# A change to a kernel

A Trainium2 kernel in raw Bass. Each change is traced through the code before it is run; then its result is given, and at the end why.

## The inputs

The reference program's inputs, by name, type and shape:

~~~text
L0_attn_a_x: float32 [2, 512, 256]
L0_attn_a_block_values: float32 [128, 64, 64, 16]
L0_attn_a_cols: int32 [128]
L0_attn_a_rows: int32 [128]
L0_attn_b_Wq: float32 [2048, 256]
L0_attn_b_Wk: float32 [512, 256]
L0_attn_b_Wv: float32 [512, 256]
L0_attn_b_Wo: float32 [256, 2048]
L0_attn_b_q_scale: float32 [128]
L0_attn_b_k_scale: float32 [128]
L0_ffn_gate_w: float32 [16, 256]
L0_ffn_w13: float32 [16, 352, 256]
L0_ffn_w2: float32 [16, 256, 176]
L0_ffn_sw13: float32 [704, 256]
L0_ffn_sw2: float32 [256, 352]
~~~

## The kernel

This version passes the check below. Parts that the changes do not touch are left out, as marked.

~~~python
from contextlib import ExitStack
import concourse.bass as bass
from concourse import mybir
F32 = mybir.dt.float32
F32R = mybir.dt.float32r
BF16 = mybir.dt.bfloat16
I32 = mybir.dt.int32
ALU = mybir.AluOpType
ACT = mybir.ActivationFunctionType
AX_X = mybir.AxisListType.X
P = 128
B, C, D = 2, 512, 256
NT = B * C // P
GC = C // P
KH = D // P
# ... lines 16 to 20 left out
OB, DB, RING = 8, 8, 6
NE, EI, TOPK = 16, 176, 6
# ... lines 23 to 27 left out
HALF = B * C // 2
HT = NT // 2
NH, NKV, HD = 16, 4, 128
REP = NH // NKV
NU = B * REP
NQ = C // P
POFF = [P * (j * (j + 1) // 2) for j in range(NQ + 1)]
TOFF = [P * sum(NQ - i for i in range(k)) for k in range(NQ + 1)]
FIRST_COLS = 2 * SHARED[0] + NE
FIRST_W2 = KH * FIRST_COLS
LN_EPS = 1e-5
QK_EPS = 1e-6
MASKED = -1e30
# ... lines 41 to 72 stand in the diff
    s = {n: cm(f"{tag}_{n}") for n in ("xt_ready", "xt_hi_done", "xt_lo_done")}
    def low_half(v, half):
        for kh in range(KH):
            b = half * KH + kh
            v.wait_ge(s["xt_hi_done"], b + 1)
            dst = slice(half * HALF, half * HALF + HALF)
            v.tensor_tensor(xt_lo[:, kh, dst], banks[b][:], xt_hi[:, kh, dst].bitcast(F32),
# ... lines 80 to 95 stand in the diff
        for b in range(halves[0] * KH, halves[-1] * KH + KH):
            half, kh = divmod(b, KH)
            a.wait_ge(s["xt_ready"], b + 1)
            a.activation(xt_hi[:, kh, half * HALF:half * HALF + HALF], banks[b][:], ACT.Copy)\
             .then_inc(s["xt_hi_done"], 1)
    return xt_hi, xt_lo, s["xt_hi_done"], s["xt_lo_done"], dict(first_half=first_half, low_half=low_half, tensor=tensor, scalar=scalar)
def first_ffn_weights(tag, cm, pm, prefetched):
    hi, lo, raw = pm["first_hi"][:], pm["first_lo"][:], pm["first_w"][:, 0:FIRST_W2]
    hi_done, lo_done = cm(f"{tag}_w13_hi_done"), cm(f"{tag}_w13_lo_done")
# ... lines 105 to 107 left out
    def low(g):
        g.wait_ge(hi_done, 1)
        g.tensor_tensor(lo, raw, hi.bitcast(F32), ALU.subtract).then_inc(lo_done, 1)
    return dict(round=round_high, low=low, hi=hi, lo=lo, hi_done=hi_done, lo_done=lo_done)
def conv_phase(nc, cm, pm, ps, ins, following, prefetch, first_weights):
    with ExitStack() as ctx:
# ... lines 114 to 116 left out
        DROW = ND * BS
# ... lines 118 to 120 left out
        xn = [shared[:, b * DB * DROW:b * DB * DROW + GC * D].rearrange("p (n t) -> p n t", n=GC) for b in range(B)]
# ... lines 122 to 146 left out
        stats, moments = sb("stats", [P, NT, 6], F32), sb("moments", [P, NT, 2], F32)
        var_eps, rstd = sb("var_eps", [P, NT], F32), sb("rstd", [P, NT], F32)
# ... lines 149 to 159 left out
        BANKS = 4
# ... lines 161 to 164 left out
        FIRST_BLOCKS = 14
# ... lines 166 to 181 left out
        def sync(sp):
# ... lines 183 to 186 left out
            def input_half(b):
                part = slice(b * GC, (b + 1) * GC)
                sp.dma_start(X[:, part, :].rearrange("p n t -> p (n t)"),
                             ins["x_tiles"][:, b * GC * D:(b + 1) * GC * D]).then_inc(x_in[b], 16)
            sp.dma_start(colrow[:, 0:1], ins["cols"].rearrange("(n a) -> n a", a=1)).then_inc(s["cr_in"], 16)
# ... lines 192 to 194 left out
            sp.dma_start(line[:, 0, :], ins["cols"].rearrange("(a n) -> a n", a=1)).then_inc(s["line_in"], 16)
# ... lines 196 to 204 left out
        def scalar(a):
            def round_input(i):
                if i == 0:
                    a.wait_ge(s["pads_ready"], 2)
                a.wait_ge(s["xn_ready"], GC * (i // 4 + 1))
                dst, src = copies(i)
                a.activation(dst(xc_hi), src, ACT.Copy).then_inc(s["xc_hi_done"], 1)
            def round_banks(st, banks=range(SB)):
# ... lines 213 to 215 left out
                for q in banks:
                    a.wait_ge(s["summed"], st * SB + q + 1)
                    sums, cols = ps[q % BANKS][:].rearrange("p (w o) -> p w o", o=OB), slice(q * OB, (q + 1) * OB)
                    a.activation(full[slot][:, :, cols], sums[:, NLOW:NW, :], ACT.Copy)
                    a.activation(ws_hi[slot][:, :, cols], sums[:, 0:NLOW, :], ACT.Copy).then_inc(s["ws_hi_done"], 1)
# ... lines 221 to 237 left out
            a.wait_ge(s["added"], 2 + 2 * NBLK)
# ... lines 239 to 243 left out
        def gpsimd(g):
            g.iota(pair_iota[:], pattern=[[NW // 2, 2], [NCB // 2, 2], [NCB, NCB // 2], [1, NCB // 2]], base=0,
                   channel_multiplier=0).then_inc(s["iota_done"], 1)
            g.memset(pm["minus_half"][:], -0.5).then_inc(s["const_done"], 1)
            g.memset(pm["ident"][:], 0.0).then_inc(s["const_done"], 1)
# ... lines 249 to 258 left out
            def clear_sums(parts):
                for q in parts:
# ... lines 261 to 263 left out
            for b in range(B):
                part = slice(b * GC, (b + 1) * GC)
                g.wait_ge(s["var_ready"], b + 1)
                g.tensor_tensor(rstd[:, part], var_eps[:, part], pm["minus_half"][:, part], ALU.pow)\
                 .then_inc(s["rstd_ready"], 1)
            g.wait_ge(s["xn_ready"], NT)
            clear_sums(range(3, ZEROED))
            g.wait_ge(s["rstd_ready"], B)
            for d in range(NDC):
                if d in (1, 2):
                    g.wait_ge(s["xc_lo_done"], 4 * d)
                if d >= 3:
                    g.wait_ge(s["added"], 2 + 2 * DB * (d - 2))
# ... lines 277 to 282 stand in the diff
            dst = X[:].rearrange("p (b g) t -> p g b t", b=B)[:, r]
            v.tensor_tensor(dst, dst, ps[4 + r][:].rearrange("p (b t) -> p b t", b=B), ALU.add)\
             .then_inc(s["x_added"], 1)
            v.wait_ge(s["x_added"], n + 1)
            following["statistics"](v, [following["order"].index(b * GC + r) for b in range(B)])
        def vector(v):
# ... lines 289 to 295 left out
            v.scalar_tensor_tensor(out=pair[:], in0=colrow_f[:, 0:1], scalar=float(NCB), in1=colrow_f[:, 1:2],
                                   op0=ALU.mult, op1=ALU.add).then_inc(s["pair_part"], 1)
# ... lines 298 to 320 left out
            def add_block(i, pairs):
# ... lines 322 to 324 left out
                for k in range(2):
# ... lines 326 to 328 left out
                    add = v.tensor_tensor(dst, dst, src, ALU.add)
                    add._wait_ge(s["added"], i * 2 + k + 1)
                    add.then_inc(s["added"], 1)
            def statistics(b):
                v.wait_ge(x_in[b], 16)
                for n in range(b * GC, (b + 1) * GC):
                    v.bn_stats(stats[:, n, :], X[:, n, :]).then_inc(s["stats_done"], 1)
            def variances(b):
                for n in range(b * GC, (b + 1) * GC):
                    v.wait_ge(s["stats_done"], n + 1)
                    v.bn_aggr(moments[:, n, :], stats[:, n, :]).then_inc(s["moments_done"], 1)
                v.wait_ge(s["moments_done"], (b + 1) * GC)
                part = slice(b * GC, (b + 1) * GC)
                v.tensor_scalar(var_eps[:, part], moments[:, part, 1], LN_EPS, None, ALU.add)                 .then_inc(s["var_ready"], 1)
            def normalize(b):
                v.wait_ge(s["rstd_ready"], b + 1)
                for n in range(b * GC, (b + 1) * GC):
                    v.tensor_scalar(xn[b][:, n - b * GC, :], X[:, n, :], moments[:, n, 0:1], rstd[:, n:n + 1],
                                    ALU.subtract, ALU.mult).then_inc(s["xn_ready"], 1)
# ... lines 348 to 358 left out
            v.scalar_tensor_tensor(out=line_sum[:], in0=line_f[:, 0, :], scalar=float(NCB // 2), in1=line_f[:, 1, :],
                                   op0=ALU.mult, op1=ALU.add).then_inc(s["cr_conv"], 1)
# ... lines 361 to 365 left out
            v.tensor_tensor(line_sum[:], line_sum[:], line_high[:, 0, :], ALU.add).then_inc(s["cr_conv"], 1)
            normalize(0)
            v.wait_ge(s["cr_conv"], 7)
            v.tensor_tensor(line_pair[:], line_sum[:], line_high[:, 1, :], ALU.add).then_inc(s["cr_conv"], 1)
# ... lines 370 to 381 left out
            v.sem_inc(s["added"], 2)
            v.wait_ge(s["cr_conv"], 8)
            pairs = load_pairs(0)
# ... lines 385 to 389 left out
            for i in range(2, FIRST_BLOCKS):
                add_block(i, pairs if i < DB else more)
            done, pairs = FIRST_BLOCKS, more
            for st in range(2, NPE):
                for q in range(SB):
                    low_banks(st, range(q, q + 1))
                    end = done + BANK_BLOCKS[st - 2][q]
                    edge = -(-done // DB) * DB
                    more = load_pairs(edge // DB) if edge < end else pairs
                    for i in range(done, end):
                        add_block(i, pairs if i < edge else more)
                    done, pairs = end, more
            for r in range(GC // 2):
                for st in range(NPE, NST):
                    low_sums(st, r)
            for n in range(2):
                add_rows(v, n)
# ... lines 407 to 412 stand in the diff
                for n in steps:
                    t.matmul(ps[4 + n % GC][:], zeros[:, 0:P], zeros[:], start=n < GC, stop=False)
# ... lines 415 to 429 left out
            def products(st, c, r, half=None):
                w, tap = pair_index(c, 2 * r), st * 2
                batch = slice(0, B) if half is None else slice(half, half + 1)
                bank = ps[4 + r][:, batch.start * D:batch.stop * D]
                hi, lo = (x[:, c, batch, bass.ds(tap, D)] for x in (xc_hi, xc_lo))
                w_hi, w_lo = (x[slot_of(st)][:, w:w + 2, :].rearrange("p c o -> p (c o)") for x in (ws_hi, ws_lo))
                for lhs, rhs in ((w_hi, hi), (w_lo, hi), (w_hi, lo)):
                    t.matmul(bank, lhs, rhs, start=False, stop=False)
# ... lines 438 to 467 left out
            def convolve_added():
                for st in range(NPE, NST):
                    convolve_piece(st, 0)
                    with t.If(flag != 0):
                        t.wait_ge(s["added"], 2 + 2 * NBLK)
# ... lines 473 to 493 left out
            for q in range(SB):
# ... lines 495 to 498 left out
                if q >= SB // 2:
                    for c, r in LOW_PAIRS[2 * q - SB:2 * q - SB + 2]:
                        products(0, c, r, 0)
            t.wait_ge(s["xc_lo_done"], 4 * B)
            for c, r in LOW_PAIRS:
                products(0, c, r, 1)
            finish_products(0)
            for st in range(2, NPE):
                sum_and_convolve(st, LAST_PACE if st == NPE - 1 else PACE)
            convolve_last_banks()
# ... lines 509 to 515 stand in the diff
    kv_hi, kv_lo = (pm["held"][:, 2 * nq + i * nkv:2 * nq + (i + 1) * nkv].rearrange("p (k f) -> p k f", k=KH)
                    for i in range(2))
    s = {n: cm(f"qkv_{n}") for n in ("w_in", "wq_hi_done", "wq_lo_done", "wkv_hi_done", "wkv_lo_done")}
    def views(raw):
        both = raw[:].rearrange("p (k f) -> p k f", k=KH)
        return both[:, :, 0:REP * HD], both[:, :, REP * HD:(REP + 2) * HD]
# ... lines 522 to 528 left out
    def low_q(p, raw, g):
        p.wait_ge(s["wq_hi_done"], g + 1)
        p.tensor_tensor(q_lo, views(raw)[0], q_hi.bitcast(F32), ALU.subtract).then_inc(s["wq_lo_done"], 1)
    return dict(parts=(q_hi, q_lo, kv_hi, kv_lo), s=s, round_kv=round_kv, round_q=round_q, low_kv=low_kv, low_q=low_q)
# ... lines 533 to 539 stand in the diff
        w_hi = [sb(f"w_hi{i}", [P, WC + D], F32R) for i in range(2)]
        w_lo = [sb(f"w_lo{i}", [P, WC + D], F32R) for i in range(2)]
        act = [sb(f"act{i}", [P, HALF], F32) for i in range(2)]
# ... lines 543 to 548 left out
        gate_rows = sb("gate_rows", [P, B * C], F32)
        table = pm["spare"]
        qkv_raw = sb("qkv_raw", [P, KH * (REP + 2) * HD], F32) if qkv is not None else None
# ... lines 552 to 570 left out
        pg, pu, py = ps[0:4:2], ps[1:4:2], ps[4:8]
        order = factors["order"]
        closed = closing[0] + closing[1]
        A, LAST = NTILE - 2, NTILE - 1
# ... lines 575 to 577 left out
        def sync(sp):
# ... lines 579 to 598 left out
            if out is not None:
                for n, q in enumerate(closed):
                    sp.wait_ge(s["x_added"], n + 1)
# ... lines 602 to 605 left out
        def gate_up_weights(m, slot, rows, gu, k):
            out_rows = rows
            if isinstance(m, int) and m == 0:
                first = k * FIRST_COLS + gu * (rows + NE)
                out_rows = rows + NE if gu == 0 else rows
            else:
                first = (k * 2 + gu) * rows
# ... lines 613 to 623 left out
        def scalar(a):
# ... lines 625 to 636 left out
            def silu(n, half, rows, reuse, part=None):
                cols, _ = columns(part)
# ... lines 639 to 641 left out
                a.activation(act[half][0:rows, cols], pg[half][0:rows, cols], ACT.Silu).then_inc(s["act_done"], 1)
            def round_h(n, half, slot, rows, reuse, part=None):
                cols, k = columns(part)
# ... lines 645 to 647 left out
                a.activation(h_hi[slot][0:rows, cols], h_f[half][0:rows, cols], ACT.Copy).then_inc(s["h_hi_done"], 1)
# ... lines 649 to 652 left out
            def round_last():
                a.wait_ge(s["last_w_in"], 32)
                for cols in (slice(0, WC), slice(WC, WC + D)):
                    a.activation(last_hi[:, cols], last_raw[:, cols], ACT.Copy).then_inc(s["last_hi_done"], 1)
            def tile(m, par, u0, next_use, rows, next_rows, opened=False):
                if not opened:
                    silu(2 * m, 0, rows, not isinstance(m, int) or m >= 1)
                if not opened:
                    round_w13(m + 1, 1 - par, next_use, next_rows, not isinstance(m, int) or m >= 1)
                if isinstance(m, int) and m == NSH - 1:
                    round_last()
                round_h(2 * m, 0, u0, rows, not isinstance(m, int) or m >= 2)
                round_w2(m, par, rows, not isinstance(m, int) or m >= 2)
                if isinstance(m, int) and m == 0:
                    copy_logits(1)
                silu(2 * m + 1, 1, rows, not isinstance(m, int) or m >= 1)
                if isinstance(m, int) and m == NSH - 1:
                    a.wait_ge(s["gate_t"], TOKEN_WEIGHTS + 1)
                    a.activation(gate_rows[:, 0:HALF], pg[0][:], ACT.Copy).then_inc(s["gate_rows_ready"], 1)
# ... lines 672 to 680 stand in the diff
                if m == 1:
                    a.wait_ge(s["gate_v"], SHIFTED)
                    a.activation(lexp[:], lsh[:], ACT.Exp).then_inc(s["gate_a"], 1)
# ... lines 684 to 693 left out
            if qkv is not None:
# ... lines 695 to 707 left out
        def gpsimd(g):
# ... lines 709 to 724 left out
            def scale_set(n, half, st, part=None):
                cols, k = columns(part)
                gates = in_set(gate_rows[:], st)
                g.wait_ge(s["act_done"], n + 1 + k)
                if part is None:
                    dst, src = (x[half][:].rearrange("p (a c) -> p a c", a=2) for x in (scaled, act))
                else:
                    dst, src, gates = scaled[half][:, cols], act[half][:, cols], gates[:, part]
                g.tensor_tensor(dst, src, gates, ALU.mult).then_inc(s["scaled_done"], 1)
            def low_last():
                for k, cols in enumerate((slice(0, WC), slice(WC, WC + D))):
                    g.wait_ge(s["last_hi_done"], k + 1)
                    g.tensor_tensor(last_lo[:, cols], last_raw[:, cols], last_hi[:, cols].bitcast(F32), ALU.subtract)\
                     .then_inc(s["last_lo_done"], 1)
            def tile(m, par, routed, rows, next_rows):
                if routed:
                    scale(2 * m, 0)
                low_w13(m + 1, 1 - par, next_rows)
                low_w2(m, par, rows)
# ... lines 744 to 750 stand in the diff
            low_last()
            g.wait_ge(s["gate_rows_ready"], 2)
            with g.Fori(0, NRT // 2 - 1) as i:
# ... lines 754 to 759 left out
            if following is not None:
                qkv["low_q"](g, qkv_raw, 0)
            scale_set(n + 2, 0, 1)
            if following is not None:
# ... lines 764 to 766 left out
            if following is not None:
                following["powers"](g, 0)
        def tiles_of(n):
            return range(order[2 * closed[n]], order[2 * closed[n]] + 2)
        def add_tokens(v, n):
            q = closed[n]
            v.wait_ge(s["y_ready"], n + 1)
            dst = X[:, order[2 * q]:order[2 * q] + 2, :].rearrange("p t d -> p (t d)")
            v.tensor_tensor(dst, dst, py[q][:], ALU.add).then_inc(s["x_added"], 1)
        def last_tokens(v):
            for n in (2, 3):
                add_tokens(v, n)
            for n in (2, 3):
# ... lines 780 to 786 stand in the diff
                return x[:].unsqueeze(2).to_broadcast([P, NT, n])
            def gate_shift():
                v.wait_ge(s["gate_t"], LOGITS + 1)
# ... lines 790 to 793 left out
            def gate_softmax():
                v.wait_ge(s["gate_a"], EXPONENTS)
                v.tensor_reduce(lsum[:], lexp[:], AX_X, ALU.add).then_inc(step, 1)
# ... lines 797 to 813 left out
            def gate_weights():
                v.wait_ge(step, 7 + 2 * NT)
                v.tensor_reduce(ssum[:], sel[:], AX_X, ALU.add).then_inc(step, 1)
                v.wait_ge(step, 8 + 2 * NT)
                v.tensor_scalar(ssum[:], ssum[:], 1e-20, None, ALU.add).then_inc(step, 1)
# ... lines 819 to 825 left out
            def hidden(n, half, rows, routed, part=None):
                cols, k = columns(part)
# ... lines 828 to 838 left out
            def low_hidden(n, half, slot, rows, part=None):
                cols, k = columns(part)
                v.wait_ge(s["h_hi_done"], n + 1 + k)
                v.wait_ge(s["h_ready"], n + 1 + k)
                v.tensor_tensor(h_lo[slot][0:rows, cols], h_f[half][0:rows, cols],
                                h_hi[slot][0:rows, cols].bitcast(F32), ALU.subtract).then_inc(s["h_lo_done"], 1)
# ... lines 845 to 871 left out
            if following is not None:
                for q in range(2):
                    v.wait_ge(s["x_added"], q + 1)
# ... lines 875 to 885 left out
        def tensor(t):
# ... lines 887 to 892 left out
            def gate_weights():
                t.wait_ge(s["comb_ready"], 1)
                t.wait_ge(s["h_ready"], 2 * NSH - 1)
                for half, bank in enumerate((pg[0], pu[0])):
                    for j in range(4):
                        mm = t.transpose(bank[:, j * P:(j + 1) * P],
                                         comb[:, 4 * half + j, :, :].rearrange("p r e -> p (r e)"), pm["ident"][:])
                    mm.then_inc(s["gate_t"], 1)
            def gate_up(n, half, m, slot, rows, reuse):
# ... lines 902 to 905 left out
                if isinstance(n, int) and n == 2:
                    t.wait_ge(s["gate_a"], LOGITS_COPIED + 1)
                tok = slice(half * HALF, (half + 1) * HALF)
                products = []
                for gu in range(2):
                    out_rows = gate_up_weights(m, slot, rows, gu, 0)[0]
                    vhi, vlo = ([gate_up_weights(m, slot, rows, gu, k)[1][part] for k in range(KH)] for part in range(2))
                    steps = [(w[k], xt_hi[:, k, tok]) for k in range(KH) for w in (vhi, vlo)]
                    steps += [(vhi[k], xt_lo[:, k, tok]) for k in range(KH)]
                    products += [(gu, q, out_rows, w, x) for q, (w, x) in enumerate(steps)]
                new_half = isinstance(n, int) and n < 2
# ... lines 917 to 922 stand in the diff
                        if q < 2 * KH and q % 2 == 0:
                            t.wait_ge(xt_hi_done, KH * n + q // 2 + 1)
                        elif q >= 2 * KH:
                            t.wait_ge(xt_done, KH * n + q - 2 * KH + 1)
                    mm = t.matmul((pg, pu)[gu][half][0:out_rows, :], w, x, start=q == 0, stop=q == 3 * KH - 1)
                mm.then_inc(s["gu_ready"], 1)
            def down(n, half, m, slot, hslot, rows, first):
# ... lines 930 to 933 left out
                for j in range(4):
                    tok = slice(j * P, (j + 1) * P)
                    bank = py[2 * half + j // 2][:, (j % 2) * D:(j % 2 + 1) * D]
                    trio = ((h_hi, vhi), (h_lo, vhi), (h_hi, vlo))
                    for q, (h, w) in enumerate(trio):
                        mm = t.matmul(bank, h[hslot][0:rows, tok], w, start=first and q == 0 and j % 2 == 0,
                                      stop=False, skip_group_check=True)
                mm.then_inc(s["down_done"], 1)
            def gate_up_set(n, half, weights, st):
                t.wait_ge(s["h_ready"], n - 1)
                whi, wlo = weights
                for gu in range(2):
                    vhi, vlo = ([x[:, (k * 2 + gu) * P:(k * 2 + gu + 1) * P] for k in range(KH)] for x in (whi, wlo))
                    steps = [(w[k], in_set(xt_hi[:, k, :], st)) for k in range(KH) for w in (vhi, vlo)]
                    steps += [(vhi[k], in_set(xt_lo[:, k, :], st)) for k in range(KH)]
                    for q, (w, x) in enumerate(steps):
                        mm = t.matmul((pg, pu)[gu][half][:], w, x, start=q == 0, stop=q == 3 * KH - 1)
                mm.then_inc(s["gu_ready"], 1)
            def down_set(hslot, weights, pairs, last):
                whi, wlo = (x[:, WC:WC + D] for x in weights)
                for p, q in pairs:
                    for j in range(2):
                        tok = slice((2 * p + j) * P, (2 * p + j + 1) * P)
                        for k, (h, w) in enumerate(((h_hi, whi), (h_lo, whi), (h_hi, wlo))):
                            mm = t.matmul(py[q][:, j * D:(j + 1) * D], h[hslot][:, tok], w, start=False,
                                          stop=last and k == 2, skip_group_check=True)
                    if last:
                        mm.then_inc(s["y_ready"], 1)
# ... lines 962 to 969 stand in the diff
                    gate_weights()
                if n >= 2:
# ... lines 972 to 979 left out
            before, at, last = ((w_hi[(A - 1) % 2], w_lo[(A - 1) % 2]), (w_hi[A % 2], w_lo[A % 2]), (last_hi, last_lo))
# ... lines 981 to 983 left out
            gate_up_set(n, 0, at, 0)
# ... lines 985 to 991 left out
            gate_up_set(n + 2, 0, at, 1)
            t.wait_ge(s["w2_lo_done"], A + 1)
            t.wait_ge(s["h_lo_done"], n + 1)
            down_set(2, at, list(enumerate(closing[0])), False)
            t.wait_ge(s["h_lo_done"], n + 2)
            down_set(3, last, list(enumerate(closing[0])), True)
# ... lines 998 to 1001 left out
            down_set(4, at, list(enumerate(closing[1])), False)
            for part in range(2):
                t.wait_ge(s["h_lo_done"], n + 4 + part)
# ... lines 1005 to 1015 stand in the diff
        wq_hi, wq_lo, wkv_hi, wkv_lo = qkv["parts"]
        oraw = sb("oraw", [P, REP * D], F32)
# ... lines 1018 to 1021 left out
        ksq = sb("ksq", [P, NT, HD], F32)
        kn = sb("kn", [P, NT, HD], F32)
        kt_hi, kt_lo = sb("kt_hi", [P, B, C], F32R), sb("kt_lo", [P, B, C], F32R)
        v_hi, v_lo = sb("v_hi", [P, NT, HD], F32R), sb("v_lo", [P, NT, HD], F32R)
        qt_hi, qt_lo = sb("qt_hi", [P, 2, C], F32R), sb("qt_lo", [P, 2, C], F32R)
        qsq = sb("qsq", [P, 2, C], F32)
# ... lines 1028 to 1040 left out
        S_BANK = ((0, 0), (0, P), (1, 0), (2, 0))
        QSUM_COL = 3 * P
        Q_BANK, T_BANK, O_BANK = 3, 4, 7
# ... lines 1044 to 1058 left out
        def sync(sp):
# ... lines 1060 to 1064 left out
            with sp.Fori(1, NKV) as g:
                sp.wait_ge(s["wq_lo_done"], g)
# ... lines 1067 to 1069 left out
        def scalar(a):
# ... lines 1071 to 1073 left out
            def square_keys(g, banks):
                for q in banks:
                    a.wait_ge(s["kv_ready"], g * 4 + (q + 1))
# ... lines 1077 to 1081 left out
            def round_values(g, banks=range(4)):
                for q in banks:
                    kv = kv_bank(g, q)[:].rearrange("p (t f) -> p t f", t=2)
                    a.activation(v_hi[:, 2 * q:2 * q + 2, :], kv[:, :, HD:2 * HD], ACT.Copy).then_inc(s["v_hi_done"], 1)
            def query(g, u):
                a.wait_ge(s["q_ready"], g * NU + (u + 1))
                a.activation(qsq[:, u % 2, :], ps[Q_BANK][:], ACT.Square).then_inc(s["qsq_done"], 1)
                a.activation(qt_hi[:, u % 2, :], ps[Q_BANK][:], ACT.Copy).then_inc(s["qt_hi_done"], 1)
# ... lines 1090 to 1099 left out
            def group_steps(g, ks, last):
                for k in ks:
                    score, turn, value, ahead = steps_of(k)
                    if score is not None:
                        sl = score % 2
                        for j in reversed(range(NQ)):
# ... lines 1106 to 1109 left out
                            bank, col = S_BANK[j]
# ... lines 1111 to 1128 left out
                    if k == 1:
                        a.wait_ge(s["o_in"], g * 16 + 16)
                        a.wait_ge(s["acc_free"], g * 4 + 4)
# ... lines 1132 to 1162 left out
        def gpsimd(p):
# ... lines 1164 to 1167 left out
                    p.tensor_tensor(krs[:, part], ksum_eps[:, part], pm["minus_half"][:, part], ALU.pow)\
# ... lines 1169 to 1171 left out
                p.tensor_tensor(qrs[:, u % 2, :], qsum[:, u % 2, :], pm["minus_half"][:, 0:NQ], ALU.pow)\
# ... lines 1173 to 1175 left out
            def low_output_weights(g, part):
                p.wait_ge(s["wo_hi_done"], g + 1)
                heads = slice(part * REP // 2, (part + 1) * REP // 2)
                cols = slice(heads.start * D, heads.stop * D)
# ... lines 1180 to 1195 left out
            factors["powers"](p, 1)
            key_factors(0, (0,))
            query_factor(0, 0)
            key_factors(0, (1,))
            with p.Fori(0, NKV - 1) as g:
                group(g, False)
# ... lines 1202 to 1207 stand in the diff
            v.tensor_tensor(dst, dst, ps[Y_BANKS[last][q]][:], ALU.add).then_inc(s["acc_free"], 1)
        def last_output(v):
            add_output(v, NKV - 1, 3, True)
            v.wait_ge(s["acc_free"], 4 * NKV + 4)
            following["statistics"](v, range(NT - 2, NT))
        def vector(v):
            def key_sums(g, b):
                v.wait_ge(s["ksum_done"], g * NT + NQ * (b + 1))
                part = slice(b * NQ, (b + 1) * NQ)
                v.tensor_scalar(ksum_eps[:, part], ksum[:, part], 1.0 / HD, QK_EPS, ALU.mult, ALU.add)\
# ... lines 1218 to 1265 left out
            def maxima(g, u, tiles):
                sl = u % 2
                for j in tiles:
                    bank, col = S_BANK[j]
# ... lines 1270 to 1286 left out
            def group_steps(g, ks, pending):
                for k in ks:
                    score, turn, value, ahead = steps_of(k)
                    first = opening(g) and k == 0
# ... lines 1291 to 1329 left out
            def group(g, last):
# ... lines 1331 to 1343 left out
                if last:
                    v.wait_ge(s["acc_free"], g * 4 + 6)
                    following["statistics"](v, range(HT))
                    following["variances"](v, 0)
                add_output(v, g, 2, last)
                if not last:
                    query_sum(g + 1, 0)
                    group_steps(g + 1, (0, 1), True)
# ... lines 1352 to 1359 stand in the diff
            key_sums(0, 0)
            ln["low_half"](v, 1)
            normal_keys(0, 0)
# ... lines 1363 to 1368 left out
            with v.Fori(0, NKV - 1) as g:
                v.wait_ge(s["acc_free"], g * 4 + 4)
                group(g, False)
            v.wait_ge(s["acc_free"], 4 * NKV)
            group(NKV - 1, True)
        def tensor(t):
            def triple(dst, lhs, rhs, start, stop, in_opened_bank=False):
                (lh, ll), (rh, rl) = lhs, rhs
                for q, (l, r) in enumerate(((lh, rh), (ll, rh), (lh, rl))):
# ... lines 1378 to 1380 left out
            def keys_and_values(g, banks):
                for q in banks:
                    for j in range(2):
                        tok = slice((2 * q + j) * P, (2 * q + j + 1) * P)
                        for k in range(KH):
                            m = triple(kv_bank(g, q)[:, j * 2 * HD:(j + 1) * 2 * HD],
# ... lines 1387 to 1407 stand in the diff
                    t.wait_ge(s["qt_lo_done"], g * NU + u)
                tok = slice(b * C, (b + 1) * C)
                col = slice(h * HD, (h + 1) * HD)
                for k in range(KH):
                    m = triple(ps[Q_BANK][:], (wq_hi[:, k, col], wq_lo[:, k, col]),
                               (xt_hi[:, k, tok], xt_lo[:, k, tok]), k == 0, k == KH - 1)
                m.then_inc(s["q_ready"], 1)
# ... lines 1415 to 1430 left out
            def open_group(g):
                for b in range(B):
                    turn_keys(g, b)
                t.wait_ge(s["wq_lo_done"], g + 1)
                query(g, 0)
            def group_steps(g, ks, last, pending=False):
                def scores(u):
# ... lines 1438 to 1440 left out
                    def diagonal(j):
                        bank, col = S_BANK[j]
# ... lines 1443 to 1447 left out
                    for j in reversed(range(NQ)):
                        bank, col = S_BANK[j]
# ... lines 1450 to 1485 left out
                for k in ks:
# ... lines 1487 to 1505 left out
                    if k == 1:
                        t.wait_ge(s["acc_free"], g * 4 + 3)
                        t.wait_ge(s["v_lo_done"], g * 4 + 4)
                    if k == 2:
                        t.wait_ge(s["acc_free"], g * 4 + 4)
# ... lines 1511 to 1529 left out
            def project(g, q, last=False, tiles=(0, 1)):
                b, j0 = divmod(2 * q, NQ)
                t.wait_ge(s["ot_lo_done"], g * NU + (REP * (b + 1)))
                for j in tiles:
                    tok = slice((j0 + j) * P, (j0 + j + 1) * P)
# ... lines 1535 to 1540 left out
            def group(g, last):
# ... lines 1542 to 1547 left out
                else:
# ... lines 1549 to 1551 left out
                    project(g, 2)
                    t.wait_ge(s["kt_lo_done"], g * B + 2 * B)
                    query_sum(g + 1, 0)
# ... lines 1555 to 1568 stand in the diff
            with t.Fori(0, NKV - 1) as g:
                group(g, False)
# ... lines 1571 to 1577 stand in the diff
        sb = lambda n, s, d: ctx.enter_context(nc.sbuf_tensor(n, s, d))
        ps = [ctx.enter_context(nc.psum_tensor(f"bank{i}", [P, 512], F32)) for i in range(8)]
        pm = {
            "X": sb("X", [P, NT, D], F32),
            "xn": sb("xn", [P, NT, D], F32),
            "ident": sb("ident", [P, P], F32),
# ... lines 1584 to 1588 left out
            "moments": sb("moments", [P, NT, 2], F32),
            "var_eps": sb("var_eps", [P, NT], F32),
            "rstd": sb("rstd", [P, NT], F32),
# ... lines 1592 to 1595 left out
            "minus_half": sb("minus_half", [P, B * NCB], F32),
            "held": sb("held", [P, 4 * KH * REP * HD], F32R),
        }
# ... lines 1599 to 1606 stand in the diff
            sp.dma_start(pm["first_w"][:, 0:FIRST_W2], ins["sw13_0"]).then_inc(first_in, 16)
            sp.dma_start(pm["first_w"][0:rows, FIRST_W2:FIRST_W2 + D], ins["sw2"][0:rows, :]).then_inc(first_in, 16)
        prefetch = [(first_ffn, lambda e: e.wait_ge(first_in, 32)),
                    (first_ffn, lambda e: e.wait_ge(first_in, 64))]
        first = [first_ffn_weights(tag, cm, pm, prefetch[i][1]) for i, tag in enumerate(("f1", "f2"))]
        rest, ended, conv = conv_phase(nc, cm, pm, ps, ins, factors[0], prefetch[0], first[0])
        rest, ended, ffn1 = ffn_phase(nc, cm, pm, ps, ins, "f1", factors[0], (6, 7, 4, 5), rest, prefetch[0],
                                      factors[1], qkv, first[0], ended, ((0, 2), (1, 3)), None)
        rest, ended, attention = attention_phase(nc, cm, pm, ps, ins, factors[1], rest, qkv, factors[2], prefetch[1],
                                                 first[1], ended)
        rest, ended, ffn2 = ffn_phase(nc, cm, pm, ps, ins, "f2", factors[2], (4, 5, 6, 7), rest, prefetch[1],
                                      None, None, first[1], ended, ((0, 1), (2, 3)), out)
        block = ctx.enter_context(nc.Block())
# ... lines 1620 to 1649 left out
def kernel(**inputs):
# ... lines 1651 to 1676 left out
    for m, rows in enumerate(SHARED):
        parts = [shared13[0, r0:r0 + rows], shared13[1, r0:r0 + rows]]
# ... lines 1679 to 1684 left out
    for name, value in layouts.items():
        value = np.ascontiguousarray(value)
        arrays[f"in_{name}"] = value
        ins[name] = nc.dram_tensor(f"in_{name}", value.shape, mybir.dt.from_np(value.dtype), kind="ExternalInput").ap()
# ... lines 1689 to 1691 left out
~~~

## The check

Each version is built for the chip and then run in the instruction-level simulator with its race detector on. The run must end, and the outputs must be finite and agree with the reference within bounds. A version can fail by a data race, a semaphore race, a deadlock, NaN or inf, wrong values, a read of memory that it has not written, or a refusal by the build. The simulator fills memory that was never written with NaN and refuses most reads of bytes that still belong to an earlier tile. The race detector takes semaphore waits and drains, with what follows from them, as order. Queue order serves between TensorE's matmuls and transposes, except in the row-tile case below; on another engine it does not order a compute instruction's write after an earlier compute instruction's read, whatever the distance. It also counts as data races, when nothing orders them, two engines on one PSUM bank and 32-partition quadrant, reads included; two matmuls from different row tiles of one tiling mode into one bank and quadrant; and two Pool instructions in which different Q7 cores both read or both write the same 16 partitions, the cores being counted from each operand's start partition. A wait on an engine's compute instruction covers its earlier compute instructions. Most reads of SBUF or PSUM bytes last written under another tensor's name are refused, padding included.

## Change 1, to the kernel above

~~~diff
--- before.py
+++ after.py
@@ -41,32 +41,37 @@
 def keep_busy(t, pm, bank, count):
     for _ in range(count):
         t.matmul(bank[:], pm["zeros"][:, 0:P], pm["zeros"][:], start=True, stop=True)
-def layernorm_factors(tag, cm, pm, order):
+def layernorm_factors(tag, cm, pm, order, parts):
     stats, moments, var_eps, rstd, X, xn = (pm[n] for n in ("stats", "moments", "var_eps", "rstd", "X", "xn"))
     s = {n: cm(f"{tag}_{n}") for n in ("stats_done", "moments_done", "var_ready", "rstd_ready", "xn_ready")}
     def statistics(v, positions):
         for n in positions:
             v.bn_stats(stats[:, n, :], X[:, order[n], :]).then_inc(s["stats_done"], 1)
-    def variances(v, half):
-        part = slice(half * HT, half * HT + HT)
-        v.wait_ge(s["stats_done"], half * HT + HT)
-        for n in range(half * HT, half * HT + HT):
+    def positions(part):
+        return range(NT)[parts[part]]
+    def through(part):
+        return sum(len(positions(i)) for i in range(part + 1))
+    def variances(v, part):
+        cols = parts[part]
+        v.wait_ge(s["stats_done"], through(part))
+        for n in positions(part):
             v.bn_aggr(moments[:, n, :], stats[:, n, :]).then_inc(s["moments_done"], 1)
-        v.wait_ge(s["moments_done"], half * HT + HT)
-        v.tensor_scalar(var_eps[:, part], moments[:, part, 1], LN_EPS, None, ALU.add).then_inc(s["var_ready"], 1)
-    def powers(g, half):
-        part = slice(half * HT, half * HT + HT)
-        g.wait_ge(s["var_ready"], half + 1)
-        g.tensor_tensor(rstd[:, part], var_eps[:, part], pm["minus_half"][:, part], ALU.pow)\
+        v.wait_ge(s["moments_done"], through(part))
+        v.tensor_scalar(var_eps[:, cols], moments[:, cols, 1], LN_EPS, None, ALU.add).then_inc(s["var_ready"], 1)
+    def powers(g, part):
+        cols = parts[part]
+        g.wait_ge(s["var_ready"], part + 1)
+        g.tensor_tensor(rstd[:, cols], var_eps[:, cols], pm["minus_half"][:, cols], ALU.pow)\
          .then_inc(s["rstd_ready"], 1)
-    def normalize(v, half):
-        v.wait_ge(s["rstd_ready"], half + 1)
-        for n in range(half * HT, half * HT + HT):
+    def normalize(v, part):
+        v.wait_ge(s["rstd_ready"], part + 1)
+        for n in positions(part):
             v.tensor_scalar(xn[:, n, :], X[:, order[n], :], moments[:, n, 0:1], rstd[:, n:n + 1],
                             ALU.subtract, ALU.mult).then_inc(s["xn_ready"], 1)
     return dict(statistics=statistics, variances=variances, powers=powers, normalize=normalize,
-                xn_ready=s["xn_ready"], order=order)
-def layernorm_engines(tag, factors, banks, fillers, ctx, nc, cm, pm, ps):
+                xn_ready=s["xn_ready"], order=order, last=len(parts) - 1,
+                ready_order=[n for part in range(len(parts)) for n in positions(part)])
+def layernorm_engines(tag, factors, banks, fillers, added, ctx, nc, cm, pm, ps):
     sb = lambda n, s, d: ctx.enter_context(nc.sbuf_tensor(f"{tag}_{n}", s, d))
     xn = pm["xn"]
     xt_hi, xt_lo = sb("xt_hi", [P, KH, B * C], F32R), sb("xt_lo", [P, KH, B * C], F32R)
@@ -80,16 +85,20 @@
                             ALU.subtract).then_inc(s["xt_lo_done"], 1)
     def first_half(v, unfinished):
         unfinished(v)
-        factors["variances"](v, 1)
+        factors["variances"](v, factors["last"])
         low_half(v, 0)
-        factors["normalize"](v, 1)
+        factors["normalize"](v, factors["last"])
     def tensor(t, half):
-        t.wait_ge(factors["xn_ready"], HT * half + HT)
-        for kh in range(KH):
-            b = half * KH + kh
-            for j in range(HT):
-                m = t.transpose(banks[b][:, j * P:(j + 1) * P], xn[:, HT * half + j, kh * P:(kh + 1) * P], pm["ident"][:])
-            m.then_inc(s["xt_ready"], 1)
+        if half == 1:
+            added(t)
+        for done in range(HT * half, HT * half + HT):
+            n = factors["ready_order"][done]
+            cols = slice((n - HT * half) * P, (n - HT * half + 1) * P)
+            t.wait_ge(factors["xn_ready"], done + 1)
+            for kh in range(KH):
+                m = t.transpose(banks[half * KH + kh][:, cols], xn[:, n, kh * P:(kh + 1) * P], pm["ident"][:])
+                if done == HT * half + HT - 1:
+                    m.then_inc(s["xt_ready"], 1)
         if half == 0:
             keep_busy(t, pm, ps[0], fillers)
     def scalar(a, halves=range(2)):
@@ -277,6 +286,7 @@
                 g.dma_start(raw_d[d % 3], ins["wtaps"][d].rearrange("p (n f) -> p n f", n=DB)).then_inc(raw_d_in[d % 3], 16)
             first_weights["low"](g)
             following["powers"](g, 0)
+            following["powers"](g, 1)
         def add_rows(v, n):
             r = LAST_ORDER[n]
             v.wait_ge(s["conv_done"], n + 1)
@@ -407,6 +417,8 @@
             following["variances"](v, 0)
             following["normalize"](v, 0)
             add_rows(v, 2)
+            following["variances"](v, 1)
+            following["normalize"](v, 1)
         def tensor(t):
             t.wait_ge(s["zeros_ready"], 1)
             def open_accumulators(steps):
@@ -509,7 +521,9 @@
             convolve_added()
     def ended(e):
         e.wait_ge(s["conv_done"], GC)
-    return (lambda v: add_rows(v, 3)), ended, (sync, scalar, gpsimd, vector, tensor)
+    def added(t):
+        t.wait_ge(s["x_added"], GC)
+    return dict(finish=lambda v: add_rows(v, 3), added=added), ended, (sync, scalar, gpsimd, vector, tensor)
 def attention_weights(cm, pm):
     nq, nkv = KH * REP * HD, KH * 2 * HD
     q_hi, q_lo = (pm["held"][:, i * nq:(i + 1) * nq].rearrange("p (k f) -> p k f", k=KH) for i in range(2))
@@ -533,7 +547,7 @@
 def ffn_phase(nc, cm, pm, ps, ins, tag, factors, turn_banks, unfinished, prefetched, following, qkv, first_weights, ended, closing, out):
     with ExitStack() as ctx:
         sb = lambda n, s, d: ctx.enter_context(nc.sbuf_tensor(f"{tag}_{n}", s, d))
-        xt_hi, xt_lo, xt_hi_done, xt_done, ln = layernorm_engines(tag, factors, [ps[i] for i in turn_banks], 2,
+        xt_hi, xt_lo, xt_hi_done, xt_done, ln = layernorm_engines(tag, factors, [ps[i] for i in turn_banks], 2, unfinished["added"],
                                                                ctx, nc, cm, pm, ps)
         WC = KH * 2 * P
         wraw = [sb(f"wraw{i}", [P, WC + D], F32) for i in range(2)]
@@ -672,9 +686,9 @@
                 round_h(2 * m + 1, 1, u0 + 1, rows, not isinstance(m, int) or m >= 2)
             rows_of = list(SHARED) + [P] * NRT
             ln["scalar"](a, (0,))
+            ln["scalar"](a, (1,))
             ended(a)
             round_w13(1, 1, 1, rows_of[1], False)
-            ln["scalar"](a, (1,))
             silu(0, 0, rows_of[0], False)
             copy_logits(0)
             for m in range(NSH):
@@ -744,7 +758,7 @@
                 if routed:
                     scale(2 * m + 1, 1)
             rows_of = list(SHARED) + [P] * NRT
-            factors["powers"](g, 1)
+            factors["powers"](g, factors["last"])
             g.wait_ge(factors["xn_ready"], NT)
             for m in range(NSH):
                 tile(m, m % 2, False, rows_of[m], rows_of[m + 1])
@@ -780,7 +794,7 @@
                 v.wait_ge(s["x_added"], n + 1)
                 following["statistics"](v, tiles_of(n))
         def vector(v):
-            ln["first_half"](v, unfinished)
+            ln["first_half"](v, unfinished["finish"])
             ln["low_half"](v, 1)
             step = s["gate_v"]
             def spread(x, n=NE):
@@ -917,6 +931,8 @@
                 if new_half:
                     products.sort(key=lambda p: (p[1] >= 2 * KH, p[0], p[1]))
                 for gu, q, out_rows, w, x in products:
+                    if isinstance(n, int) and n == 0 and gu == 0 and q == 2 * KH:
+                        ln["tensor"](t, 1)
                     if isinstance(n, int) and n == 2 and gu == 1 and q == 0:
                         turn_logits()
                     if new_half and gu == 0:
@@ -962,8 +978,6 @@
             ln["tensor"](t, 0)
             for n in range(2 * NSH):
                 gate_up(n, n % 2, n // 2, (n // 2) % 2, SHARED[n // 2], n >= 2)
-                if n == 0:
-                    ln["tensor"](t, 1)
                 if n == 3:
                     t.wait_ge(s["gate_v"], SHIFTED)
                 if n == 2 * NSH - 1:
@@ -1005,11 +1019,13 @@
                 down_set(5, last, [(part, closing[1][part])], True)
     def ended_ffn(e):
         e.wait_ge(s["y_ready"], 4)
-    return last_tokens, ended_ffn, (sync, scalar, gpsimd, vector, tensor)
+    def added(t):
+        t.wait_ge(s["x_added"], 4)
+    return dict(finish=last_tokens, added=added), ended_ffn, (sync, scalar, gpsimd, vector, tensor)
 def attention_phase(nc, cm, pm, ps, ins, factors, unfinished, qkv, following, prefetch, first_weights, ended):
     with ExitStack() as ctx:
         sb = lambda n, s, d: ctx.enter_context(nc.sbuf_tensor(f"at_{n}", s, d))
-        xt_hi, xt_lo, xt_hi_done, xt_done, ln = layernorm_engines("at", factors, [ps[i] for i in (4, 6, 5, 7)], 3, ctx, nc, cm, pm,
+        xt_hi, xt_lo, xt_hi_done, xt_done, ln = layernorm_engines("at", factors, [ps[i] for i in (4, 6, 5, 7)], 3, unfinished["added"], ctx, nc, cm, pm,
                                                                ps)
         GW = (REP + 2) * HD
         wraw = sb("wraw", [P, KH * GW], F32)
@@ -1202,6 +1218,7 @@
             group(NKV - 1, True)
             first_weights["low"](p)
             following["powers"](p, 0)
+            following["powers"](p, 1)
         def add_output(v, g, q, last=False):
             v.wait_ge(s["y_ready"], g * 4 + (q + 1))
             dst = X[:, 2 * q:2 * q + 2, :].rearrange("p t d -> p (t d)")
@@ -1352,8 +1369,10 @@
                 else:
                     v.wait_ge(s["acc_free"], g * 4 + 7)
                     following["statistics"](v, range(HT, NT - 2))
+                    following["variances"](v, 1)
                     following["normalize"](v, 0)
-            ln["first_half"](v, unfinished)
+                    following["normalize"](v, 1)
+            ln["first_half"](v, unfinished["finish"])
             v.wait_ge(s["scale_in"], 32)
             v.tensor_tensor(kq_scale[:], scales[:, 0:1], scales[:, 1:2], ALU.mult).then_inc(s["scale_ready"], 1)
             v.sem_inc(s["acc_free"], 4)
@@ -1387,21 +1406,36 @@
                                        (xt_hi[:, k, tok], xt_lo[:, k, tok]),
                                        (wkv_hi[:, k, :], wkv_lo[:, k, :]), k == 0, k == KH - 1)
                     m.then_inc(s["kv_ready"], 1)
-            def first_keys_and_values(banks, high_ready, low_ready):
-                def products(q, pairs, first, last):
-                    steps = [(j, k, x, w) for j in range(2) for k in range(KH) for x, w in pairs]
-                    for n, (j, k, x, w) in enumerate(steps):
+            def first_keys_and_values(banks, ready, between=None):
+                def products(q, k, pairs, first, last):
+                    steps = [(j, x, w) for j in range(2) for x, w in pairs]
+                    for n, (j, x, w) in enumerate(steps):
                         tok = slice((2 * q + j) * P, (2 * q + j + 1) * P)
                         m = t.matmul(kv_bank(0, q)[:, j * 2 * HD:(j + 1) * 2 * HD], x[:, k, tok], w[:, k, :],
                                      start=first and n == 0, stop=last and n == len(steps) - 1,
                                      skip_group_check=True)
                     return m
-                t.wait_ge(xt_hi_done, high_ready)
-                for q in banks:
-                    products(q, ((xt_hi, wkv_hi), (xt_hi, wkv_lo)), True, False)
-                t.wait_ge(xt_done, low_ready)
-                for q in banks:
-                    products(q, ((xt_lo, wkv_hi),), False, True).then_inc(s["kv_ready"], 1)
+                for k in range(KH):
+                    t.wait_ge(xt_hi_done, ready + k + 1)
+                    for q in banks:
+                        products(q, k, ((xt_hi, wkv_hi), (xt_hi, wkv_lo)), k == 0, False)
+                if between is not None:
+                    between()
+                for k in range(KH):
+                    t.wait_ge(xt_done, ready + k + 1)
+                    for q in banks:
+                        m = products(q, k, ((xt_lo, wkv_hi),), False, k == KH - 1)
+                        if k == KH - 1:
+                            m.then_inc(s["kv_ready"], 1)
+            def first_query(low):
+                tok, col = slice(0, C), slice(0, HD)
+                steps = [(k, wq_hi, xt_lo) for k in range(KH)] if low else \
+                        [(k, w, xt_hi) for k in range(KH) for w in (wq_hi, wq_lo)]
+                for n, (k, w, x) in enumerate(steps):
+                    m = t.matmul(ps[Q_BANK][:], w[:, k, col], x[:, k, tok], start=not low and n == 0,
+                                 stop=low and n == len(steps) - 1)
+                if low:
+                    m.then_inc(s["q_ready"], 1)
             def query(g, u):
                 b, h = divmod(u, REP)
                 if u >= 1:
@@ -1555,14 +1589,14 @@
                     group_steps(g + 1, (0, 1), False, pending=True)
             ln["tensor"](t, 0)
             t.wait_ge(s["wkv_lo_done"], 1)
-            first_keys_and_values((0, 1), KH, KH)
+            t.wait_ge(s["wq_lo_done"], 1)
+            first_keys_and_values((0, 1), 0, lambda: first_query(False))
             ln["tensor"](t, 1)
-            t.wait_ge(s["wq_lo_done"], 1)
-            query(0, 0)
-            first_keys_and_values((2,), 2 * KH, 2 * KH)
+            first_query(True)
+            first_keys_and_values((2,), KH)
             turn_keys(0, 0)
             query_sum(0, 0)
-            first_keys_and_values((3,), 2 * KH, 2 * KH)
+            first_keys_and_values((3,), KH)
             t.wait_ge(s["v_lo_done"], 2)
             t.wait_ge(s["kt_lo_done"], 1)
             group_steps(0, (0, 1), False)
@@ -1571,7 +1605,9 @@
             group(NKV - 1, True)
     def ended_attention(e):
         e.wait_ge(s["y_ready"], 4 * NKV)
-    return last_output, ended_attention, (sync, scalar, gpsimd, vector, tensor)
+    def added(t):
+        t.wait_ge(s["acc_free"], 4 * NKV + 4)
+    return dict(finish=last_output, added=added), ended_attention, (sync, scalar, gpsimd, vector, tensor)
 def build(nc, ins, out):
     with ExitStack() as ctx:
         cm = lambda n: ctx.enter_context(nc.semaphore(n))
@@ -1599,8 +1635,11 @@
         qkv = attention_weights(cm, pm)
         natural = tuple(range(NT))
         lower_rows_first = tuple(b * GC + r for pair in ((2, 3), (0, 1)) for b in range(B) for r in pair)
-        factors = [layernorm_factors(tag, cm, pm, order)
-                   for tag, order in (("f1", lower_rows_first), ("at", natural), ("f2", natural))]
+        half = slice(0, HT)
+        factors = [layernorm_factors(tag, cm, pm, order, parts) for tag, order, parts in (
+            ("f1", lower_rows_first, (half, slice(HT, NT, 2), slice(HT + 1, NT, 2))),
+            ("at", natural, (half, slice(HT, NT))),
+            ("f2", natural, (half, slice(HT, NT - 2), slice(NT - 2, NT))))]
         first_in = cm("first_in")
         def first_ffn(sp):
             rows = SHARED[0]
~~~

### Trace

1. Diff in order.
 - `layernorm_factors` takes `parts`. `variances`, `powers` and `normalize` work per part, and the dict gains `last` and `ready_order`.
 - `layernorm_engines` takes `added`. `first_half` uses the last part. `tensor` waits per tile on `xn_ready` and alternates two banks.
 - Conv: Pool gains `powers(g, 1)`, Vector gains `variances(1)` and `normalize(1)`, and `added` waits `x_added` 4.
 - FFN: scalar's `(1,)` moves before `ended(a)`, Pool uses `last`, and `ln["tensor"](t, 1)` moves inside `gate_up`.
 - Attention: Pool gains `powers(p, 1)`, Vector gains part 1, `first_keys_and_values` runs k outermost, `first_query` is new, and `added` waits `acc_free` 20.
 - Build: parts are f1 0-3 / 4,6 / 5,7; at 0-3 / 4-7; f2 0-3 / 4,5 / 6,7.

2. Do the counts in `layernorm_factors` agree? For f1, `through` gives 4, 6, 8. `bn_aggr` runs on 4 and 6, then `moments_done` 6 is waited, and `var_eps[:, 4:8:2]` is two columns. `5:8:2` is also two columns, 5 and 7. The operands are strided fp32 in SBUF, legal on Vector and Pool. Each of var, rstd and xn counts in part order. At and f2 give 4, 8 and 4, 6, 8. The counts agree.

3. Does f1 part 1 have its statistics when it runs? `lower_rows_first` is (2,3,6,7,0,1,4,5). Row r=0 sits at positions 4 and 6, r=1 at 5 and 7. `add_rows(v, 2)` must therefore have r=0. `LAST_ORDER` is in lines left out. With 2 and 3 first and 0 third, the stats of 4 and 6 exist; the count alone would not prove it. The split into 4,6 and 5,7 is built for that order. This rests on an unseen value.

4. X and the small tensors in conv. `add_rows` waits `x_added` n+1 before the statistics, so `normalize(v, 1)` reads finished X tiles 0 and 4. Its `rstd` comes from `powers(g, 1)`, which waits `var_ready` 2. Vector waits `rstd_ready` 2, so the later write of `var_eps` 5 and 7 follows Pool's read. Pool's write of `rstd` 5 and 7 waits `var_ready` 3, which follows `normalize(1)` on Vector. Even if the strided ranges were compared as whole spans, they are ordered. Both Pool operations cover all partitions from the same start, so each core keeps its own 16.

5. The transposes, f1. `ready_order` is [0,1,2,3,4,6,5,7]. With done=4, n=4, columns 0:128, wait 5. With done=5, n=6, columns 256:384, wait 6. With done=6, n=5, columns 128:256, wait 7. With done=7, n=7, wait 8. `normalize` writes 4,6 then 5,7, so each wait names its own tile. `xt_ready` rises only at done 3 and 7, kh 0 then kh 1, giving 1,2 and 3,4. By then every transpose of that bank has been issued earlier on TensorE, which completes matmuls in order.

6. Can an early transpose meet Vector in a bank? Half 1 writes ps[4] and ps[5] for every tile, and tile 4 is ready before `add_rows(v, 3)` has read the r=1 bank. That would be a collision by the Trainium skill's PSUM page, which counts any two engines on one bank and quadrant. `added(t)` comes first: `t.wait_ge(s["x_added"], GC)`, met only by the fourth add. Half 0 uses ps[6], ps[7]; `xn_ready` 1 follows the adds of rows 2 and 3 on Vector.

7. Attention half 0 uses ps[4], ps[6]. f1 closes (0,2) first, so `py[0]` and `py[2]` were read before `normalize(0)`. Half 1 uses ps[5], ps[7] after `x_added` 4. f2 half 1 uses ps[6], ps[7] after `acc_free` 20: `sem_inc` 4 plus 16 adds is exactly 20, the last being `add_output(v, NKV - 1, 3, True)`. f2 half 0 waits `xn_ready` 1, whose writer comes after `add_output` q=2. Which bank q=3 uses stands in an omitted line, but the old wait for 4 did not cover that add either; its order against that add is unchanged.

8. `ln["tensor"](t, 1)` inside `gate_up`, n=0. The sort puts gu0 q0-3, gu1 q0-3, then gu0 q4, where the call sits once. Open groups are in ps[0] and ps[1]; the transposes touch only `banks[2]` and `banks[3]`, so their clears reach no open group. `keep_busy` on ps[0] belongs to half 0, before q0.

9. Is there a cycle with the scalar move? Scalar waits `xt_ready` 3,4 before `round_w13(1)`. TensorE needs `xn_ready` 8; Vector needs `xt_hi_done` 2 (scalar half 0, earlier) and `rstd_ready` 3 (Pool, before the tiles of its phase). The `w13` weights of m=0 are rounded in the preceding phase. Nothing shown there needs `round_w13(1)` or `ended(a)` on scalar. No cycle.

10. Writing xt_hi half 1 before `ended(a)`: could it hit memory that conv still reads? The activation waits `xt_ready` 3, a TensorE increment behind all its conv matmuls, so it implies what `conv_done` GC implies. The same holds for `y_ready`.

11. `first_keys_and_values((0, 1), 0, ...)`. k=0 waits high 1; in each bank n=0 has start and j=1 finds cleared bits and overwrites. k=1 waits 2 and adds. Low waits 1, 2; stop and `kv_ready` come at k=1. Banks 2 and 3 wait 3, 4. The product set is the same as before.

12. `first_query(False)` writes ps[3] earlier. Its last users are f1's `pu[1]` reads on Vector; TensorE waited the final `h_lo_done` before its last `down_set`, and `hidden` precedes that. wq is covered by the moved `wq_lo_done` wait. The group stays open over ps[5], ps[7] transposes, then `first_query(True)` adds two low terms with xt_lo already waited at 2. `q_ready` rises once. For u=0 the slices and six products equal those of `query(0, 0)`.

13. Vector then waits `ksum_done` for banks 0 and 1: those groups finish before half 1's transposes, which need only `normalize(last)`, placed earlier on Vector. No stall.

14. f2 part 1 in attention: statistics 4,5 bring `stats_done` to 6, `variances(1)` precedes both normalizes, and Pool gives `powers` 0 and 1. xn[4], xn[5] were last read by attention's transposes, long before the `y_ready` that Vector waited on. In conv, xn[4] and xn[6] are now written while conv still runs; no printed line uses `pm["xn"]` there.

15. Weighing. No fault follows from the printed lines. The riskiest new access is tile 4's transpose into ps[5] beside the last accumulator add, closed by `t.wait_ge(s["x_added"], GC)`. What remains is unseen: `LAST_ORDER`, and whether conv borrows `pm["xn"]`. The forecast is a pass.

Verdict before the run: it passes the check (chance of passing: 84 in 100).

### Result

The version passed the check. It also gave the right result on a Trainium2 chip.

## Why change 1 passed

A near version failed with a data race:

~~~text
PsumBankConflict: PSUM bank conflict (core 0): PE WRITE(bank5) and the earlier DVE READ(bank5) both use PSUM bank 5, partitions 0-31, and nothing orders them: the earlier instruction is DVE instruction #375 and engine PE is only synchronized with DVE instructions through #373.
Prior Instruction I-3896 : DVE TensorTensor wait:S[cv_conv_done]>=4 out=[dt.float32@X_set+256:[[2048, 128], [1024, 2], [1, 256]]] in=[dt.float32@X_set+256:[[2048, 128], [1024, 2], [1, 256]], dt.float32@bank5_set:[[512, 128], [1, 512]]] op=AluOpType.add  update:S[cv_x_added]++1
[cut]
~~~

From that version to this one (the hunks that bear on the fault; 4 others are left out):

~~~diff
--- before.py
+++ after.py
@@ -72,5 +72,5 @@
                 xn_ready=s["xn_ready"], order=order, last=len(parts) - 1,
                 ready_order=[n for part in range(len(parts)) for n in positions(part)])
-def layernorm_engines(tag, factors, banks, fillers, ctx, nc, cm, pm, ps):
+def layernorm_engines(tag, factors, banks, fillers, added, ctx, nc, cm, pm, ps):
     sb = lambda n, s, d: ctx.enter_context(nc.sbuf_tensor(f"{tag}_{n}", s, d))
     xn = pm["xn"]
@@ -90,4 +90,6 @@
         factors["normalize"](v, factors["last"])
     def tensor(t, half):
+        if half == 1:
+            added(t)
         for done in range(HT * half, HT * half + HT):
             n = factors["ready_order"][done]
@@ -520,5 +522,7 @@
     def ended(e):
         e.wait_ge(s["conv_done"], GC)
-    return (lambda v: add_rows(v, 3)), ended, (sync, scalar, gpsimd, vector, tensor)
+    def added(t):
+        t.wait_ge(s["x_added"], GC)
+    return dict(finish=lambda v: add_rows(v, 3), added=added), ended, (sync, scalar, gpsimd, vector, tensor)
 def attention_weights(cm, pm):
     nq, nkv = KH * REP * HD, KH * 2 * HD
@@ -544,5 +548,5 @@
     with ExitStack() as ctx:
         sb = lambda n, s, d: ctx.enter_context(nc.sbuf_tensor(f"{tag}_{n}", s, d))
-        xt_hi, xt_lo, xt_hi_done, xt_done, ln = layernorm_engines(tag, factors, [ps[i] for i in turn_banks], 2,
+        xt_hi, xt_lo, xt_hi_done, xt_done, ln = layernorm_engines(tag, factors, [ps[i] for i in turn_banks], 2, unfinished["added"],
                                                                ctx, nc, cm, pm, ps)
         WC = KH * 2 * P
~~~

The easiest place to break is half 1 of `tensor(t, half)` in the first feed-forward phase. Its banks are ps[4] and ps[5] (`turn_banks` (6, 7, 4, 5)), the convolution's accumulators for r=0 and r=1. `normalize(v, 1)` now runs before `add_rows(v, 3)`, so `t.wait_ge(factors["xn_ready"], done + 1)` is met at 5 while one accumulator is still unread.

`added(t)` at the head of half 1 keeps it right. It waits `x_added` at GC = 4, and the fourth increment sits on that last add.

The near version lacked that call. Its message names the add: `cv_conv_done` >= 4, `cv_x_added`++1, reading bank5, with `X_set+256` and step 1024, hence tiles 1 and 5, r=1. TensorE was synchronized only through #373, and the add is #375. Likely #373 is the first of part 1's two normalizations and the bank5 write is tile 4's kh=1 transpose; the message does not name that write.

The rule is that two engines on one PSUM bank and quadrant need an order. It comes from the message and the PSUM page. That page says such pairs raise an error on trn2. The near version on a chip: not run.

In the kernel before the change, half 1 waited `xn_ready` 8, which followed the last add.

The trace in hindsight. The forecast was right. Step 6 decided it: it named the transpose of tile 4 against the r=1 add and closed it with `t.wait_ge(s["x_added"], GC)`, the pair that the near version's message shows.

Step 13 is false where it says half 1's transposes "need only `normalize(last)`": they also wait `x_added` 4 through `added(t)`, as step 7 had counted. That add stands in `last_tokens`, earlier on Vector, so there is still no stall.

Step 3 rested on the unseen `LAST_ORDER`; the message shows r=1 added last, as assumed. Steps 7, 12 and 14 leaned on omitted lines (the `Y_BANKS` values, Vector's `pu[1]` reads, possible uses of `pm["xn"]`). The pass shows no fault there in the simulator.

To carry over. When a coarse wait is split into finer counts so that TensorE can start earlier, list what else the old final count implied, above all another engine's last read of the target PSUM bank, and look for a separate wait that covers it.
